# A change to a kernel

A Trainium2 kernel in raw Bass. Each change is traced through the code before it is run; then its result is given, and at the end why.

## The inputs

The reference program's inputs, by name, type and shape:

~~~text
L0_attn_a_x: float32 [1, 2048, 128]
L0_attn_a_w_qkv: float32 [384, 128]
L0_attn_a_w_out: float32 [128, 128]
L0_attn_b_ln_scale: float32 [128]
L0_attn_b_ln_bias: float32 [128]
L0_attn_b_Wq: float32 [128, 1024]
L0_attn_b_Wkv: float32 [128, 512]
L0_attn_b_qn_scale: float32 [64]
L0_attn_b_qn_bias: float32 [64]
L0_attn_b_kn_scale: float32 [64]
L0_attn_b_kn_bias: float32 [64]
L0_attn_b_Wout: float32 [1024, 128]
L0_ffn_Wqkv: float32 [6, 128, 3072]
L0_ffn_q_scale: float32 [6, 64]
L0_ffn_k_scale: float32 [6, 64]
L0_ffn_Wo: float32 [6, 1024, 128]
L0_ffn_ln_g: float32 [6, 128]
L0_ffn_ln_b: float32 [6, 128]
L0_ffn_W1: float32 [6, 128, 682]
L0_ffn_b1: float32 [6, 682]
L0_ffn_W2: float32 [6, 341, 128]
L0_ffn_b2: float32 [6, 128]
~~~

## The kernel

This version passes the check below. Parts that the changes do not touch are left out, as marked.

~~~python
from contextlib import ExitStack
import numpy as np
import concourse.bass as bass
from concourse import mybir
F32 = mybir.dt.float32
F32R = mybir.dt.float32r
BF16 = mybir.dt.bfloat16
ALU = mybir.AluOpType
ACT = mybir.ActivationFunctionType
AX = mybir.AxisListType
S = 2048
D = 128
NCH = S // 128
NB = S // 512
DEPTH = 6
H, DH = 16, 64
# ... lines 17 to 20 left out
AH = 8
START = 1
NEG = -1.0e30
def shape_constants():
# ... lines 25 to 38 left out
    half = np.arange(0, DH, 2, dtype=f)
# ... lines 40 to 46 left out
    scale = base[None, :] ** power[:, None]
# ... lines 48 to 58 left out
    cols = [hi_q * 1.0 - lo_q, lo_q * 1.0, hi_k * 1.0 - lo_k, lo_k * 1.0,
            ((r == 24) | (r == 25)) * 1.0,
            np.where(i < 64, 1.0, -1.0), np.where(i < 64, 0.0, 1.0)]
    parts["rows"] = np.stack(cols, 1).astype(f)
    parts["sum_rows"] = ((i[:, None] // 32 == i[None, :] // 32) & (i[:, None] % 32 == 8)).astype(f)
    at, place = 0, {}
# ... lines 65 to 68 left out
def build(nc, A, out, place, stages=("A", "S0", "B", "S1")):
    n_const = A["shape_constants"].shape[1]
    ctx = ExitStack()
    with ctx:
        def sem(name):
            return ctx.enter_context(nc.semaphore(name))
        def sb(name, shape, dt=F32, at=ctx):
            return at.enter_context(nc.sbuf_tensor(name, shape, dt))
        consts = sb("consts", [128, n_const])
        def const(name):
            a, n = place[name]
            return consts[:, a:a + n]
        ident = const("ident")
        ident_b = sb("ident_b", [128, 128], BF16)
        mask_qk = sb("mask_qk", [128, 128], BF16)
        mask_kq = sb("mask_kq", [128, 128], BF16)
# ... lines 85 to 87 left out
        XM = sb("XM", [128, S])
# ... lines 89 to 91 left out
        normed = sb("normed", [128, S])
# ... lines 93 to 95 left out
        slot = [ctx.enter_context(nc.psum_tensor(f"slot{i}", [128, 1024], F32)) for i in range(4)]
        rows_dram = nc.dram_tensor("rows_dram", (2, 64, 128), F32).ap()
        B_RING = 4
        mem = ExitStack()
        x_nat = sb("x_nat", [128, NCH, D], F32, mem)
        wqkv_nat = sb("wqkv_nat", [128, 3, D], F32, mem)
        wout_nat = sb("wout_nat", [128, D], F32, mem)
        wq_rows = sb("wq_rows", [128, 16, 32], F32, mem)
        wk_rows = sb("wk_rows", [128, 16, 32], F32, mem)
# ... lines 105 to 126 stand in the diff
        mem = ExitStack()
        b_wq = sb("b_wq", [128, INNER], F32, mem)
        b_wkv = sb("b_wkv", [128, 512], F32, mem)
        b_wout = sb("b_wout", [128, 8, D], F32, mem)
        b_wmean = sb("b_wmean", [128, 20], F32, mem)
        b_cols = sb("b_cols", [128, 6], F32, mem)
        z2 = XA[:, 1:S + 1]
# ... lines 134 to 151 left out
        mem = ExitStack()
# ... lines 153 to 187 left out
        names = ("consts_in x_in wa_in setup_pool setup_dve setup_act xm_done "
# ... lines 189 to 194 left out
                 "gate_mm gelu_done hid_done w2_mm f_done stack_in stack_out "
                 "tr_x tr_wo wa_rows a_w a_qk a_round a_scaled a_split a_v a_vsb a_s1 a_max a_comb a_neg a_nt "
                 "a_hi a_lo a_dma a_s a_exp a_pv a_osb a_bc a_inv a_on a_y a_yadd "
# ... lines 198 to 205 stand in the diff
        block = ctx.enter_context(nc.Block())
        def pe_mean(pe, o, src):
            pe.matmul(o[:, 0:512], const("centre128"), src, start=True, stop=True).then_inc(s["ln_mean"], 1)
# ... lines 209 to 262 left out
        def dve_affine(dve, idx, dst, g, bias):
            def finish(b, c, r):
                cols = slice(b * 512, b * 512 + 512)
                dve.tensor_tensor(dst[:, cols], c, r, ALU.mult).then_inc(s["ln_half"], 1)
# ... lines 267 to 270 left out
        def dve_plain(dve, idx, dst):
            def finish(b, c, r):
                dve.tensor_tensor(dst[:, b * 512:b * 512 + 512], c, r, ALU.mult).then_inc(s["ln_half"], 1)
                dve.wait_ge(s["ln_half"], START + idx * NB + b + 1)
                dve.sem_inc(s["ln_done"], 1)
# ... lines 276 to 308 left out
        def sp_stack(sp, call):
# ... lines 310 to 348 left out
            def window_values(g, c):
                par = c % 2
                sp.wait_ge(s["v_sb"], START + g + c + 1)
                sp.sem_inc(s["passed"], 1)
# ... lines 353 to 552 left out
                    pe.sem_inc(s["passed"], 1)
# ... lines 554 to 624 left out
        def act_stack(act, call):
# ... lines 626 to 635 left out
            def step(layer, g, f, k, lo, hi):
# ... lines 637 to 735 left out
                if b is not None:
# ... lines 737 to 739 left out
                    act.activation(normed[:, 0:512], normed[:, 0:512], ACT.Identity, scale=ffn_cols[:, 0:1],
                                   bias=ffn_cols[:, 1:2]).then_inc(s["ln_done"], 1)
# ... lines 742 to 745 left out
        def pool_stack(pool, call):
# ... lines 747 to 752 left out
            def sin_half(i, c, done):
                src = raw[i].rearrange("p (h x d) -> p h x d", h=H, x=2)
# ... lines 755 to 812 left out
        def dve_stack(dve, call):
            n0 = norms_before(call)
            names_of = ("rot_q_cos", "rot_q_sin", "rot_k_cos", "rot_k_sin")
            def heads(a):
# ... lines 817 to 828 left out
            def step(layer, g, f, k, lo, hi):
# ... lines 830 to 883 left out
                if c is not None:
                    dve.wait_ge(s["y_mm"], START + g + c + 1)
                    t0 = (c % NCH) * 128
                    for p, o in ((slice(0, 64), 0), (slice(64, 128), 1)):
                        dve.tensor_tensor(XB[p, t0 + o:t0 + o + 128], XA[p, t0 + o:t0 + o + 128],
                                          slot[2][p, 512:640], ALU.add).then_inc(s["xb_done"], 1)
                b = at.block(7)
                if b is not None:
                    dve.wait_ge(s["ln_bc"], START + n0 + f + b + 1)
                    dve.wait_ge(s["ln_centred"], START + n0 + f + b + 1)
                    dve.wait_ge(s["value_mm"], START + 3 * (f + b))
# ... lines 895 to 900 left out
                if c is not None:
                    dve.wait_ge(s["k_evac"], START + g + c + 1)
                    dve.tensor_reduce(norm2[1][:, :], heads(sq[1][:, :]), AX.X, ALU.add).then_inc(s["ck_done"], 1)
# ... lines 904 to 925 left out
                if b is not None:
                    if b % NB == 0:
                        dve.wait_ge(s["b2_in"], START + 16 * (layer + DEPTH * call + b // NB + 1))
                    dve.wait_ge(s["w2_mm"], START + f + b + 1)
                    t0 = (b % NB) * 512
                    for p, o in ((slice(0, 64), 0), (slice(64, 128), 1)):
                        cols = slice(t0 + o, t0 + o + 512)
                        dve.scalar_tensor_tensor(out=XA[p, cols], in0=slot[3][p, 512:1024], scalar=ffn_cols[p, 2:3],
                                                 in1=XB[p, cols], op0=ALU.add, op1=ALU.add).then_inc(s["f_done"], 1)
# ... lines 935 to 943 left out
                if c is not None:
                    dve.wait_ge(s["xh_done"], START + g + c + 1)
                    dve.tensor_tensor(x_lo[c % 4][:, :], XA[:, c * 128:c * 128 + 128], x_hi[c % 4][:, :].bitcast(F32),
                                      ALU.subtract).then_inc(s["xc_done"], 1)
                c = at.chunk(4)
                if c is not None:
# ... lines 950 to 952 left out
                    dve.tensor_tensor(Os[:, :].rearrange("p (j x d) -> p j x d", x=2, d=DH),
                                      slot[1][:, :].rearrange("p (x j k) -> p j x k", x=2, k=64),
                                      row_inv[:, :].rearrange("p (j x) -> p j x", x=2).unsqueeze(3)
                                      .to_broadcast([128, 8, 2, DH]), ALU.mult).then_inc(s["on_done"], 1)
            def hide(layer, f, b, nth):
                j, a, m = VALUE_TILES[nth]
                if nth == 0 and b % NB == 0:
                    dve.wait_ge(s["value_b_in"], START + 48 * (layer + DEPTH * call + b // NB + 1))
# ... lines 961 to 963 left out
                dve.wait_ge(s["value_mm"], START + 3 * (f + b) + nth + 1)
                dve.scalar_tensor_tensor(out=hidden[0:m, j, :], in0=VALUE[j][0:m, :], scalar=b1[0:m, 0, j:j + 1],
                                         in1=gate[0:m, j, :], op0=ALU.add, op1=ALU.mult).then_inc(s["hid_done"], 1)
            dve.wait_ge(s["stack_in"], START + NB * (call + 1) * 2)
            dve.wait_ge(s["scales_in"], START + 96 * ((DEPTH + 1) * call + 1))
            for i, name in enumerate(names_of):
                dve.tensor_tensor(rot[i][:, :].rearrange("p (c d) -> p c d", d=DH),
                                  const(name).rearrange("p (c d) -> p c d", d=DH),
                                  qk_scales[:, i:i + 1, :].to_broadcast([128, NCH, DH]), ALU.mult)\
                   .then_inc(s["tables_done"], 1)
            read_steps(dve, call, step, 11)
            for b in range(NB):
                dve.wait_ge(s["f_done"], START + 2 * (BLOCKS * (call + 1) - NB + b + 1))
                for p, o in ((slice(0, 64), 0), (slice(64, 128), 1)):
                    dve.tensor_tensor(XM[p, b * 512:b * 512 + 512], XM[p, b * 512:b * 512 + 512],
# ... lines 979 to 988 stand in the diff
            sp.dma_start(wqkv_nat[:, :, :], A["w_qkv"].rearrange("(c p) d -> p c d", p=128)).then_inc(s["wa_in"], 16)
            sp.dma_start(wout_nat[:, :], A["w_out"]).then_inc(s["wa_in"], 16)
# ... lines 991 to 1000 stand in the diff
            for c in range(NCH):
                mm = pe.transpose(slot[c // 8][:, (c % 8) * 128:(c % 8) * 128 + 128], x_nat[:, c, :], ident)
            mm.then_inc(s["tr_x"], 1)
            pe.wait_ge(s["wa_in"], START + 32)
            for c in range(3):
                mm = pe.transpose(slot[2][:, c * 128:(c + 1) * 128], wqkv_nat[:, c, :], ident)
# ... lines 1007 to 1012 left out
        def act_setup(act):
            act.wait_ge(s["tr_x"], START + 1)
            for i in range(2):
                act.activation(XM[:, i * 1024:(i + 1) * 1024], slot[i][:, :], ACT.Copy).then_inc(s["setup_act"], 1)
            act.wait_ge(s["tr_wo"], START + 1)
            act.activation(wout_rows[:, :, :].rearrange("p g n -> p (g n)"), slot[3][:, 0:512], ACT.Copy)\
               .then_inc(s["setup_act"], 1)
        def dve_setup(dve):
# ... lines 1021 to 1027 stand in the diff
            dve.wait_ge(s["setup_dve"], START + 1)
            dve.wait_ge(s["wa_in"], START + 32)
            dve.tensor_copy(wout_pad[:, :, 0:AH], wout_nat[:, :].rearrange("p (h d) -> p h d", d=AH))\
               .then_inc(s["wa_rows"], 1)
            dve.wait_ge(s["consts_in"], START + 16)
            dve.tensor_copy(ident_b[:, :], ident)
            dve.tensor_copy(mask_qk[:, :], const("mask_qk"))
            dve.tensor_copy(mask_kq[:, :], const("mask_kq"))
# ... lines 1036 to 1038 left out
            wt = slot[2][:, 0:384].rearrange("p (c h d) -> p c h d", c=3, d=AH)
            for rep in range(3):
                rows = slice(AH * rep, AH * rep + AH)
                dve.tensor_scalar(wq_rows[:, :, rows], wt[:, 0], AH ** -0.5, None, ALU.mult)
# ... lines 1043 to 1239 stand in the diff
                eng.wait_ge(s["setup_act"], START + 3)
                eng.wait_ge(s["setup_dve"], START + 3)
            else:
# ... lines 1243 to 1249 left out
        def dve_into(dve, call):
            n = ln_into(call)
            xm_ready(dve, call)
            def finish(b, c, r):
# ... lines 1254 to 1258 left out
                dve.sem_inc(s["ln_half"], 1)
                dve.sem_inc(s["ln_done"], 1)
# ... lines 1261 to 1264 left out
        def sp_grouped(sp):
# ... lines 1266 to 1275 left out
            for m in range(PAIRS * NB):
                par, b, side = m // NB % 2, m % NB, m % 2
                sp.wait_ge(s["b_his"], START + m + 1)
                sp.sem_inc(s["passed"], 1)
# ... lines 1280 to 1284 left out
                sp.sem_inc(s["passed"], 1)
# ... lines 1286 to 1333 left out
        def pe_head(pe, head, o):
            kind, i, b = head
# ... lines 1336 to 1359 left out
        def act_head_high(act, head):
            kind, i, b = head
# ... lines 1362 to 1379 left out
                pool.sem_inc(s["passed"], 1)
# ... lines 1381 to 1394 left out
        def dve_head_low(dve, head):
            kind, i, b = head
# ... lines 1397 to 1409 left out
        def pe_max_unit(pe, pair, n, o):
            i, hh, u = n // 4, n // 2 % 2, n % 2
            par, kv = pair % 2, pair // 2 % 2
# ... lines 1413 to 1426 left out
        def pe_beside(pe, p, n):
# ... lines 1428 to 1430 left out
            last = NB * p + w - 1
# ... lines 1432 to 1474 left out
            if k == 14 and v:
                if first:
                    pe.wait_ge(s["ln_half"], norms_to(first))
                kv, half = v
# ... lines 1479 to 1491 left out
        def project(pe, last):
            pe.wait_ge(s["b_on"], START + last + 1)
            pe.wait_ge(s["b_invd"], START + 4 * (last + 1))
            pe.matmul(HEAD, b_wout[:, last // NB, :], Ob[:, :], start=True, stop=True).then_inc(s["b_y"], 1)
        def pe_grouped(pe):
# ... lines 1497 to 1520 left out
            def scores(p, n):
                at = B_UNITS * p + n
                qb, k, par, kv = n // 16, n % 16, p % 2, p // 2 % 2
                if at >= 2:
                    pe.wait_ge(s["b_exp"], START + at - 1)
                if k == 0:
                    pe.wait_ge(s["b_dma"], START + 64 * (NB * p + qb + 1))
                o = slot[n % 2]
                for hh in range(2):
                    pe.matmul(o[:, 512 * hh:512 * hh + 512], KA[kv][:, 128 * k:128 * k + 128],
                              QA[par][hh][:, 512 * qb:512 * qb + 512], start=True, stop=False)
                    mm = pe.matmul(o[:, 512 * hh:512 * hh + 512], KB[kv][:, 128 * k:128 * k + 128],
                                   QB[par][hh][:, 512 * qb:512 * qb + 512], start=False, stop=True)
                mm.then_inc(s["b_s"], 1)
            def values(at):
                p, window, k = at // B_UNITS, at // 16, at % 16
                if at % B_UNITS == 0:
                    pe.wait_ge(s["b_vsb"], START + 2 * (p // 2 + 1))
                pe.wait_ge(s["b_exp"], START + at + 1)
                if k == 0:
                    pe.wait_ge(s["b_rnd"], START + window)
                for hh in range(2):
                    mm = pe.matmul(slot[3][64 * hh:64 * hh + 64, 0:512], Vb[p // 2 % 2][:, k, :],
                                   Pb[:, at % B_RING, 512 * hh:512 * hh + 512], start=(k == 0), stop=(k == 15),
                                   skip_group_check=True)
                mm.then_inc(s["b_pv"], 1)
            def sums(last):
                pe.wait_ge(s["b_psum"], START + 15 * (last + 1))
                pe.wait_ge(s["b_yadd"], START + last)
                pe.wait_ge(s["ln_half"], norms_before_window(last // NB, last % NB + 1))
                for hh in range(2):
                    mm = pe.matmul(slot[3][64 * hh:64 * hh + 64, 512:1024], ones[:, 0:64],
                                   b_sum[:, last % 2, 512 * hh:512 * hh + 512], start=True, stop=True,
                                   skip_group_check=True)
                mm.then_inc(s["b_lsum"], 1)
# ... lines 1556 to 1577 left out
        def act_beside(act, p, n, before):
# ... lines 1579 to 1591 left out
            if before and k == 14 and v:
                kv, half = v
# ... lines 1594 to 1598 left out
        def act_grouped(act):
# ... lines 1600 to 1611 left out
            def take_output(last):
                act.wait_ge(s["b_pv"], START + 16 * (last + 1))
                act.wait_ge(s["b_on"], START + last)
                act.activation(Oc[:, :], slot[3][:, 0:512], ACT.Copy).then_inc(s["b_rnd"], 1)
# ... lines 1616 to 1637 left out
                pool.sem_inc(s["passed"], 1)
# ... lines 1639 to 1643 left out
            pool.sem_inc(s["passed"], 1)
# ... lines 1645 to 1668 left out
        def dve_combine(dve, m):
            rows = slice(8 * (m % NB), 8 * (m % NB) + 8)
            dve.wait_ge(s["b_max"], START + 16 * (m + 1))
            dve.tensor_tensor(b_nmax[:, rows].rearrange("p (h i) -> p i h", h=2),
                              b_pmax[:, rows, 0].rearrange("p (i h) -> p i h", h=2),
                              b_pmax[:, rows, 1].rearrange("p (i h) -> p i h", h=2), ALU.max).then_inc(s["b_comb"], 1)
        def dve_beside(dve, p, n, before):
            k, w = n % 16, n // 16
            first, second = heads_beside(p, w)
            m, last = maxima_before(p, w), NB * p + w - 1
# ... lines 1679 to 1710 left out
        def invert(dve, last, j):
            if j == 0:
                dve.wait_ge(s["b_lsum"], START + last + 1)
            cols = slice(128 * j, 128 * j + 128)
            dve.reciprocal(b_inv[:, cols], slot[3][:, 512 + 128 * j:640 + 128 * j]).then_inc(s["b_invd"], 1)
        def scale(dve, last):
            dve.wait_ge(s["b_rnd"], START + last + 1)
            dve.wait_ge(s["b_invd"], START + 4 * (last + 1))
            dve.wait_ge(s["b_y"], START + last)
            dve.tensor_tensor(Ob[:, :], Oc[:, :], b_inv[:, :], ALU.mult).then_inc(s["b_on"], 1)
        def add(dve, last):
            dve.wait_ge(s["b_y"], START + last + 1)
            cols = block_columns(last % NB)
            dve.tensor_tensor(XM[:, cols], XM[:, cols], HEAD, ALU.add).then_inc(s["b_yadd"], 1)
# ... lines 1725 to 1773 left out
        def final_ready(eng):
# ... lines 1775 to 1780 left out
            else:
                eng.wait_ge(s["a_yadd"], START + 16)
# ... lines 1783 to 1801 left out
        def start_counts(eng, which):
            for name in names[which::5]:
                eng.sem_inc(s[name], START)
        @block.sync
        def _(sp):
# ... lines 1807 to 1820 left out
        def _(pool):
# ... lines 1822 to 1834 left out
        def _(act):
            start_counts(act, 2)
            act_setup(act)
# ... lines 1838 to 1844 stand in the diff
            if "B" in stages:
                act_grouped(act)
            if "S1" in stages:
# ... lines 1848 to 1852 left out
        def _(dve):
# ... lines 1854 to 1866 left out
        def _(pe):
# ... lines 1868 to 1902 left out
~~~

## The check

Each version is built for the chip and then run in the instruction-level simulator with its race detector on. The run must end, and the outputs must be finite and agree with the reference within bounds. A version can fail by a data race, a semaphore race, a deadlock, NaN or inf, wrong values, a read of memory that it has not written, or a refusal by the build. The simulator fills memory that was never written with NaN and refuses most reads of bytes that still belong to an earlier tile. The race detector takes semaphore waits and drains, with what follows from them, as order. Queue order serves between TensorE's matmuls and transposes, except in the row-tile case below; on another engine it does not order a compute instruction's write after an earlier compute instruction's read, whatever the distance. It also counts as data races, when nothing orders them, two engines on one PSUM bank and 32-partition quadrant, reads included; two matmuls from different row tiles of one tiling mode into one bank and quadrant; and two Pool instructions in which different Q7 cores both read or both write the same 16 partitions, the cores being counted from each operand's start partition. A wait on an engine's compute instruction covers its earlier compute instructions. Most reads of SBUF or PSUM bytes last written under another tensor's name are refused, padding included.

## Change 1, to the kernel above

~~~diff
--- before.py
+++ after.py
@@ -105,22 +105,18 @@
         wv_cols = sb("wv_cols", [128, D], F32, mem)
         wout_pad = sb("wout_pad", [128, 16, 32], F32, mem)
         wout_rows = sb("wout_rows", [128, 4, D], F32, mem)
-        gq_w = sb("gq_w", [128, D], F32, mem)
-        gk_w = sb("gk_w", [128, D], F32, mem)
-        gv_w = sb("gv_w", [128, 32], F32, mem)
-        go_w = sb("go_w", [128, D], F32, mem)
         rounded = sb("rounded", [128, 2, 1024], F32R, mem)
         scaled = sb("scaled", [128, 2, 1024], F32, mem)
-        QT = sb("QT", [128, S], F32R, mem)
-        KT = sb("KT", [128, S], F32R, mem)
-        V4 = sb("V4", [128, NCH, 4, 32], F32, mem)
-        part_max = sb("part_max", [128, 64, 2], F32, mem)
-        neg_max = sb("neg_max", [128, 128], F32, mem)
-        neg_hi = sb("neg_hi", [64, 128], F32R, mem)
-        neg_lo = sb("neg_lo", [64, 128], F32R, mem)
+        QT = [sb(f"QT{i}", [128, S], F32R, mem) for i in range(2)]
+        KT = [sb(f"KT{i}", [128, S], F32R, mem) for i in range(2)]
+        V4 = [sb(f"V4{i}", [128, NCH, 4, 32], F32, mem) for i in range(2)]
+        part_max = sb("part_max", [128, NCH, 4, 4], F32, mem)
+        neg_max = sb("neg_max", [128, 64], F32, mem)
+        neg_hi = sb("neg_hi", [16, 128], F32R, mem)
+        neg_lo = sb("neg_lo", [16, 128], F32R, mem)
         Pa = sb("Pa", [128, 4, 1024], F32, mem)
         Oa = sb("Oa", [128, 512], F32, mem)
-        sum_inv = sb("sum_inv", [128, 512], F32, mem)
+        sum_inv = sb("sum_inv", [128, 16], F32, mem)
         On = sb("On", [128, 512], F32, mem)
         out_nat = sb("out_nat", [128, NCH, D], F32, mem)
         mem.close()
@@ -198,8 +194,9 @@
                  "wb_in wsum_done wmean_done wcen_done wk_done wq_done wv_done wo_done b_rnd b_qhi b_qlo b_khi b_klo b_kcur b_v b_vsb "
                  "b_s1 b_max b_comb b_neg b_nt b_his b_los b_dma b_s a_rows b_rows passed b_psum b_lsum "
                  "b_exp b_pv b_invd b_on b_y b_yadd b_ones b_zero tr_out out_sb out_done "
-                 "wk_raw_in w2_in gate_b_in value_b_in ln_cols_in b2_in value_mm").split()
+                 "wk_raw_in w2_in gate_b_in value_b_in ln_cols_in b2_in value_mm a_ispread").split()
         s = {n: sem(n) for n in names}
+        SETUP_POOL = 6
         LN_A, LN_S0 = 0, int("A" in stages)
         LN_B = LN_S0 + (1 + DEPTH) * ("S0" in stages)
         LN_S1 = LN_B + 2 + 4 * 3
@@ -979,10 +976,29 @@
                                       XA[p, b * 512 + o:b * 512 + o + 512], ALU.add).then_inc(s["xm_done"], 1)
         A_PE_ROWS = 24
         XM0 = 8 * ("S0" in stages)
-        QB_UNITS = [4 * q + 4 for q in range(NB)]
-        A_UNITS = sum(QB_UNITS)
-        A_TILES = [(i, u) for i in range(NCH) for u in range(1 + (i >= 8))]
-        PER_HEAD = len(A_TILES)
+        A_GROUPS = 4
+        A_UNITS = [(qb, k) for qb in range(NB) for k in range(4 * qb + 4)]
+        A_ALL = [(g, n) for g in range(A_GROUPS) for n in range(len(A_UNITS))]
+        A_PAIRS = [("qk", 0), ("v",)]
+        for b_ in range(NB):
+            if b_:
+                A_PAIRS.append(("qk", b_))
+            A_PAIRS += [("max", i, u, hp) for i in range(4 * b_, 4 * b_ + 4) for u in range(b_ + 1) for hp in range(2)]
+        A_TILES = 2 * sum(pair[0] == "max" for pair in A_PAIRS)
+        A_TURN = {11: 0, 17: 1, 29: 2}
+        A_TURN_ALONE = {14: 0, 31: 1, 56: 2}
+        def pairs_beside(n, half):
+            at, of = 2 * n + half, 2 * len(A_UNITS)
+            return range(-(-len(A_PAIRS) * at // of), -(-len(A_PAIRS) * (at + 1) // of))
+        def tiles_before(g, j):
+            return A_TILES * g + 2 * sum(pair[0] == "max" for pair in A_PAIRS[:j])
+        def turn_beside(g, n):
+            if n == 9:
+                return NB * g + NB - 1
+            return NB * (g + 1) + A_TURN[n] if n in A_TURN and g + 1 < A_GROUPS else None
+        def turns_done(g, n):
+            return max((m for gg, x in A_ALL if (gg, x) <= (g, n) for m in (turn_beside(gg, x),) if m is not None),
+                       default=NB - 2) + 1
         def sp_setup(sp):
             sp.dma_start(consts[:, :], A["shape_constants"]).then_inc(s["consts_in"], 16)
             sp.dma_start(x_nat[:, :, :], A["x"][0].rearrange("(c p) d -> p c d", p=128)).then_inc(s["x_in"], 16)
@@ -991,10 +1007,12 @@
         def pool_setup(pool):
             pool.memset(minus_half[:, :], -0.5).then_inc(s["setup_pool"], 1)
             pool.memset(ones[:, :], 1.0).then_inc(s["setup_pool"], 1)
-            pool.memset(V4[:, :, :, :], 0.0).then_inc(s["setup_pool"], 1)
-            pool.wait_ge(s["setup_pool"], START + 3)
-            pool.memset(V4[:, :, :, 8:9], 1.0).then_inc(s["setup_pool"], 1)
+            for i in range(2):
+                pool.memset(V4[i][:, :, :, :], 0.0).then_inc(s["setup_pool"], 1)
             pool.wait_ge(s["setup_pool"], START + 4)
+            for i in range(2):
+                pool.memset(V4[i][:, :, :, 8:9], 1.0).then_inc(s["setup_pool"], 1)
+            pool.wait_ge(s["setup_pool"], START + SETUP_POOL)
         def pe_setup(pe):
             pe.wait_ge(s["consts_in"], START + 16)
             pe.wait_ge(s["x_in"], START + 16)
@@ -1021,7 +1039,6 @@
             dve.memset(wq_rows[:, :, :], 0.0)
             dve.memset(wk_rows[:, :, :], 0.0)
             dve.memset(wout_pad[:, :, :], 0.0)
-            dve.memset(part_max[:, :, :], -3.0e38)
             dve.memset(neg_max[:, :], 0.0)
             dve.memset(XA[64:128, 0:1], 0.0)
             dve.memset(XB[64:128, 0:1], 0.0).then_inc(s["setup_dve"], 1)
@@ -1043,197 +1060,281 @@
                 dve.tensor_copy(wk_rows[:, :, rows], wt[:, 1])
             dve.tensor_copy(wv_cols[:, :], slot[2][:, 256:384]).then_inc(s["setup_dve"], 1)
         def sp_first(sp):
-            with sp.Fori(0, 4) as g:
-                sp.wait_ge(s["a_hi"], START + g + 1)
+            for m in range(NB * A_GROUPS):
+                par, b, side = m // NB % 2, m % NB, m % 2
+                sp.wait_ge(s["a_hi"], START + m + 1)
                 sp.sem_inc(s["passed"], 1)
-                sp.wait_ge(s["a_lo"], START + g + 1)
+                sp.wait_ge(s["a_lo"], START + m + 1)
                 for j, src in enumerate((neg_hi, neg_lo)):
-                    sp.dma_start(rows_dram[j], src[:, :].bitcast(F32)).then_inc(s["a_rows"], 16)
-                sp.wait_ge(s["a_rows"], START + 32 * (g + 1))
+                    sp.dma_start(rows_dram[j, 16 * side:16 * side + 16, :], src[:, :].bitcast(F32))\
+                      .then_inc(s["a_rows"], 16)
+                sp.wait_ge(s["a_rows"], START + 32 * (m + 1))
+                sp.sem_inc(s["passed"], 1)
+                sp.wait_ge(s["a_dma"], START + 128 * m)
                 for hh in range(4):
                     for j in range(2):
                         r = 32 * hh + A_PE_ROWS + j
-                        sp.dma_start(QT[r:r + 1, :].bitcast(F32),
-                                     rows_dram[j:j + 1, 16 * hh:16 * hh + 16, :].rearrange("a i t -> a (i t)"))\
-                          .then_inc(s["a_dma"], 16)
+                        sp.dma_start(QT[par][r:r + 1, 512 * b:512 * b + 512].bitcast(F32),
+                                     rows_dram[j:j + 1, 16 * side + 4 * hh:16 * side + 4 * hh + 4, :]
+                                     .rearrange("a i t -> a (i t)")).then_inc(s["a_dma"], 16)
+        def pe_pair(pe, g, j):
+            kind, par = A_PAIRS[j][0], g % 2
+            last_g, last_j = (g, j - 1) if j else (g - 1, len(A_PAIRS) - 1)
+            last = A_PAIRS[last_j]
+            if kind == "max":
+                _, i, u, hp = A_PAIRS[j]
+                if last[0] != "max":
+                    pe.wait_ge(s["a_split"], START + NB * g + i // 4 + 1)
+                width = min(512, 128 * (i + 1) - 512 * u)
+                for e in range(2):
+                    if last[0] == "max":
+                        pe.wait_ge(s["a_max"], START + tiles_before(g, j) - 1 + e)
+                    elif last[0] == "v":
+                        pe.wait_ge(s["a_vsb"], START + g + 1)
+                    rows = slice(32 * (2 * hp + e), 32 * (2 * hp + e) + A_PE_ROWS)
+                    mm = pe.matmul(slot[2][:, 512 * e:512 * e + width], QT[par][rows, 128 * i:128 * i + 128],
+                                   KT[par][rows, 512 * u:512 * u + width], start=True, stop=True)
+                    if u < i // 4:
+                        mm.then_inc(s["a_s1"], 1)
+                if u == i // 4:
+                    for e in range(2):
+                        pe.matmul(slot[2][:, 512 * e + width - 128:512 * e + width], ident_b[:, :], mask_qk[:, :],
+                                  start=False, stop=True, skip_group_check=True).then_inc(s["a_s1"], 1)
+            else:
+                if last_g >= 0:
+                    if last[0] == "max":
+                        pe.wait_ge(s["a_max"], START + tiles_before(g, j))
+                    else:
+                        pe.wait_ge(s["a_split"], START + NB * g + 1)
+                if kind == "qk":
+                    cols = slice(512 * A_PAIRS[j][1], 512 * A_PAIRS[j][1] + 512)
+                    for e, w in enumerate((wq_rows, wk_rows)):
+                        mm = pe.matmul(slot[2][:, 512 * e:512 * e + 512],
+                                       w[:, 4 * g:4 * g + 4, :].rearrange("p h r -> p (h r)"), normed[:, cols],
+                                       start=True, stop=True)
+                    mm.then_inc(s["a_qk"], 1)
+                else:
+                    for k in range(NCH):
+                        mm = pe.matmul(slot[2][:, 32 * k:32 * k + 32], normed[:, k * 128:k * 128 + 128],
+                                       wv_cols[:, 32 * g:32 * g + 32], start=True, stop=True)
+                    mm.then_inc(s["a_v"], 1)
+        def pe_turn(pe, m):
+            pe.wait_ge(s["a_comb"], START + m + 1)
+            pe.transpose(slot[3][0:16, 512:640], neg_max[:, 16 * (m % NB):16 * (m % NB) + 16], ident)\
+              .then_inc(s["a_nt"], 1)
         def pe_first(pe):
             pe_norm(pe, LN_A, lambda b: XM[:, b * 512:b * 512 + 512],
                     lambda b: (pe.wait_ge(s["setup_act"], START + 3), pe.wait_ge(s["setup_dve"], START + 3),
-                               pe.wait_ge(s["setup_pool"], START + 4)))
+                               pe.wait_ge(s["setup_pool"], START + SETUP_POOL)))
             pe.wait_ge(s["ln_done"], START + NB)
-            with pe.Fori(0, 4) as g:
-                pe.wait_ge(s["a_w"], START + g + 1)
-                for b in range(NB):
-                    if b == 3:
-                        pe.wait_ge(s["a_yadd"], START + 4 * g)
-                    for i, w in enumerate((gq_w, gk_w)):
-                        mm = pe.matmul(slot[b][:, i * 512:(i + 1) * 512], w[:, :], normed[:, b * 512:b * 512 + 512],
-                                       start=True, stop=True)
-                    mm.then_inc(s["a_qk"], 1)
-                pe.wait_ge(s["a_split"], START + 4 * g + 1)
-                for k in range(NCH):
-                    mm = pe.matmul(slot[0][:, 32 * k:32 * k + 32], normed[:, k * 128:k * 128 + 128], gv_w[:, :],
+            for j in range(len(A_PAIRS)):
+                if j in A_TURN_ALONE:
+                    if A_TURN_ALONE[j]:
+                        pe.wait_ge(s["a_lo"], START + A_TURN_ALONE[j])
+                    pe_turn(pe, A_TURN_ALONE[j])
+                pe_pair(pe, 0, j)
+            def scores(at, half):
+                g, n = A_ALL[at]
+                qb, k = A_UNITS[n]
+                c0, par = max(0, 128 * (k - 4 * qb)), g % 2
+                if at:
+                    pe.wait_ge(s["a_exp"], START + 2 * at + half - 1)
+                if k == 0 and half == 0:
+                    pe.wait_ge(s["a_dma"], START + 128 * (NB * g + qb + 1))
+                o = slot[half]
+                for e in range(2):
+                    hh = 2 * half + e
+                    rows = slice(32 * hh, 32 * hh + A_PE_ROWS + 2)
+                    mm = pe.matmul(o[:, 512 * e + c0:512 * e + 512], KT[par][rows, 128 * k:128 * k + 128],
+                                   QT[par][rows, 512 * qb + c0:512 * qb + 512], start=True, stop=True)
+                if k >= 4 * qb:
+                    for e in range(2):
+                        mm = pe.matmul(o[:, 512 * e + c0:512 * e + c0 + 128], ident_b[:, :], mask_kq[:, :],
+                                       start=False, stop=True, skip_group_check=True)
+                mm.then_inc(s["a_s"], 1)
+            def values(at):
+                g, n = A_ALL[at]
+                qb, k = A_UNITS[n]
+                c0 = max(0, 128 * (k - 4 * qb))
+                if n == 0:
+                    pe.wait_ge(s["a_vsb"], START + g + 1)
+                pe.wait_ge(s["a_exp"], START + 2 * at + 2)
+                if k == 0:
+                    pe.wait_ge(s["a_osb"], START + NB * g + qb)
+                for hh in range(4):
+                    mm = pe.matmul(slot[3][32 * hh:32 * hh + 32, c0:512], V4[g % 2][:, k, hh, :],
+                                   Pa[:, (2 * at + hh // 2) % 4, 512 * (hh % 2) + c0:512 * (hh % 2) + 512],
+                                   start=(k == 0), stop=(k >= 4 * qb), skip_group_check=True)
+                mm.then_inc(s["a_pv"], 1)
+            def sums(last):
+                pe.wait_ge(s["a_osb"], START + last + 1)
+                pe.wait_ge(s["a_yadd"], START + last)
+                heads = const("sum_rows").rearrange("p (h r) -> p h r", r=32)[:, :, 0]
+                for c in range(4):
+                    mm = pe.matmul(slot[3][:, 512 + 4 * c:516 + 4 * c], Oa[:, 128 * c:128 * c + 128], heads,
                                    start=True, stop=True)
-                mm.then_inc(s["a_v"], 1)
-                pe.wait_ge(s["a_vsb"], START + g + 1)
-                pe.wait_ge(s["a_split"], START + 4 * g + 4)
-                n = 0
-                for hh in range(4):
-                    rows = slice(32 * hh, 32 * hh + A_PE_ROWS)
-                    for i, u in A_TILES:
-                        if n >= 4:
-                            pe.wait_ge(s["a_max"], START + 4 * PER_HEAD * g + n - 3)
-                        width = min(1024, 128 * (i + 1) - 1024 * u)
-                        last = 128 * (i + 1) - 1024 * u <= 1024
-                        for a in range(0, width, 512):
-                            m = min(512, width - a)
-                            diag = last and a + m == width
-                            mm = pe.matmul(slot[n % 4][:, a:a + m], QT[rows, 128 * i:128 * i + 128],
-                                           KT[rows, 1024 * u + a:1024 * u + a + m], start=True, stop=True)
-                            if diag:
-                                mm = pe.matmul(slot[n % 4][:, width - 128:width], ident_b[:, :], mask_qk[:, :],
-                                               start=False, stop=True, skip_group_check=True)
-                        mm.then_inc(s["a_s1"], 1)
-                        n += 1
-                pe.wait_ge(s["a_neg"], START + g + 1)
-                pe.transpose(slot[0][:, 0:128], neg_max[:, :], ident).then_inc(s["a_nt"], 1)
-                pe.wait_ge(s["a_dma"], START + 128 * (g + 1))
-                units = [(qb, k) for qb in range(NB) for k in range(QB_UNITS[qb])]
-                def scores(n):
-                    qb, k = units[n]
-                    c0 = max(0, 128 * (k - 4 * qb))
-                    for half in range(2):
-                        h2 = 2 * n + half
-                        if h2 >= 3:
-                            pe.wait_ge(s["a_exp"], START + 2 * A_UNITS * g + h2 - 2)
-                        for e in range(2):
-                            hh = 2 * half + e
-                            rows = slice(32 * hh, 32 * hh + A_PE_ROWS + 2)
-                            diag = k >= 4 * qb
-                            o = slot[h2 % 3]
-                            mm = pe.matmul(o[:, 512 * e + c0:512 * e + 512], KT[rows, 128 * k:128 * k + 128],
-                                           QT[rows, 512 * qb + c0:512 * qb + 512], start=True, stop=True)
-                            if diag:
-                                mm = pe.matmul(o[:, 512 * e + c0:512 * e + c0 + 128], ident_b[:, :], mask_kq[:, :],
-                                               start=False, stop=True, skip_group_check=True)
-                        mm.then_inc(s["a_s"], 1)
-                def values(n):
-                    qb, k = units[n]
-                    c0 = max(0, 128 * (k - 4 * qb))
-                    pe.wait_ge(s["a_exp"], START + 2 * A_UNITS * g + 2 * n + 2)
-                    if k == 0:
-                        pe.wait_ge(s["a_osb"], START + 4 * g + qb)
+                mm.then_inc(s["a_bc"], 1)
+            def spread(last):
+                pe.wait_ge(s["a_inv"], START + last + 1)
+                for c in range(4):
                     for hh in range(4):
-                        mm = pe.matmul(slot[3][32 * hh:32 * hh + 32, c0:512], V4[:, k, hh, :],
-                                       Pa[:, (2 * n + hh // 2) % 4, 512 * (hh % 2) + c0:512 * (hh % 2) + 512],
-                                       start=(k == 0), stop=(k >= 4 * qb), skip_group_check=True)
-                    mm.then_inc(s["a_pv"], 1)
-                def sums(qb):
-                    pe.wait_ge(s["a_osb"], START + 4 * g + qb + 1)
-                    pe.wait_ge(s["a_yadd"], START + 4 * g + qb)
-                    pe.matmul(slot[3][:, 512:1024], const("sum_rows"), Oa[:, :], start=True, stop=True)\
-                      .then_inc(s["a_bc"], 1)
-                def project(qb):
-                    pe.wait_ge(s["a_on"], START + 4 * g + qb + 1)
-                    pe.matmul(slot[3][:, 512:1024], go_w[:, :], On[:, :], start=True, stop=True)\
-                      .then_inc(s["a_y"], 1)
-                scores(0)
-                for n, (qb, k) in enumerate(units):
-                    if n + 1 < len(units):
-                        scores(n + 1)
-                    values(n)
-                    if qb >= 1 and k == 1:
-                        sums(qb - 1)
-                    if qb >= 1 and k == 5:
-                        project(qb - 1)
-                sums(NB - 1)
-                project(NB - 1)
+                        at = 4 * c + hh
+                        mm = pe.matmul(slot[3][32 * hh:32 * hh + 32, 512 + 128 * c:640 + 128 * c],
+                                       sum_inv[:, at:at + 1].to_broadcast([128, 32]), ident, start=True, stop=True)
+                mm.then_inc(s["a_ispread"], 1)
+            def project(last):
+                pe.wait_ge(s["a_on"], START + last + 1)
+                pe.matmul(slot[3][:, 512:1024], wout_rows[:, last // NB, :], On[:, :], start=True, stop=True)\
+                  .then_inc(s["a_y"], 1)
+            scores(0, 0)
+            scores(0, 1)
+            for at, (g, n) in enumerate(A_ALL):
+                qb, k = A_UNITS[n]
+                last, turned = NB * g + qb - 1, turn_beside(g, n)
+                for half in range(2):
+                    if at + 1 < len(A_ALL):
+                        scores(at + 1, half)
+                    if half:
+                        values(at)
+                        if k == 1 and last >= 0:
+                            pe.wait_ge(s["a_lo"], START + turns_done(g, n))
+                            sums(last)
+                        if k == 2 and last >= 0:
+                            spread(last)
+                        if k == 3 and last >= 0:
+                            project(last)
+                        if turned is not None:
+                            pe.wait_ge(s["a_yadd"], START + max(last + 1, 0))
+                            pe.wait_ge(s["a_lo"], START + turned)
+                            pe_turn(pe, turned)
+                    if g + 1 < A_GROUPS:
+                        for j in pairs_beside(n, half):
+                            pe_pair(pe, g + 1, j)
+            sums(NB * A_GROUPS - 1)
+            spread(NB * A_GROUPS - 1)
+            project(NB * A_GROUPS - 1)
+        def act_pair(act, g, j):
+            kind = A_PAIRS[j][0]
+            if kind == "qk":
+                b = A_PAIRS[j][1]
+                m = NB * g + b
+                act.wait_ge(s["a_qk"], START + m + 1)
+                act.wait_ge(s["a_split"], START + max(m - 1, 0))
+                act.activation(rounded[:, b % 2, :], slot[2][:, :], ACT.Copy).then_inc(s["a_round"], 1)
+                act.wait_ge(s["a_round"], START + m + 1)
+                act.activation(scaled[:, b % 2, 0:512], rounded[:, b % 2, 0:512].bitcast(F32), ACT.Copy,
+                               scale=const("rows")[:, 0:1])
+                act.activation(scaled[:, b % 2, 512:1024], rounded[:, b % 2, 512:1024].bitcast(F32),
+                               ACT.Identity, scale=const("rows")[:, 2:3], bias=const("rows")[:, 4:5])\
+                   .then_inc(s["a_scaled"], 1)
+            if kind == "v":
+                act.wait_ge(s["a_v"], START + g + 1)
+                act.activation(V4[g % 2][:, :, :, 0:AH].rearrange("p k h d -> p (k h) d"),
+                               slot[2][:, 0:512].rearrange("p (x d) -> p x d", d=AH), ACT.Copy)\
+                   .then_inc(s["a_vsb"], 1)
+        def act_turn(act, m):
+            act.wait_ge(s["a_nt"], START + m + 1)
+            act.wait_ge(s["a_rows"], START + 32 * m)
+            act.activation(neg_hi[:, :], slot[3][0:16, 512:640], ACT.Copy, scale=-1.0).then_inc(s["a_hi"], 1)
         def act_first(act):
-            act.wait_ge(s["setup_pool"], START + 4)
+            act.wait_ge(s["setup_pool"], START + SETUP_POOL)
             act_norm(act, LN_A)
-            with act.Fori(0, 4) as g:
-                for b in range(NB):
-                    act.wait_ge(s["a_qk"], START + 4 * g + b + 1)
-                    act.activation(rounded[:, b % 2, :], slot[b][:, :], ACT.Copy).then_inc(s["a_round"], 1)
-                    act.wait_ge(s["a_round"], START + 4 * g + b + 1)
-                    act.wait_ge(s["a_split"], START + 4 * g + (b - 1 if b >= 2 else 0))
-                    act.activation(scaled[:, b % 2, 0:512], rounded[:, b % 2, 0:512].bitcast(F32), ACT.Copy,
-                                   scale=const("rows")[:, 0:1])
-                    act.activation(scaled[:, b % 2, 512:1024], rounded[:, b % 2, 512:1024].bitcast(F32),
-                                   ACT.Identity, scale=const("rows")[:, 2:3], bias=const("rows")[:, 4:5])\
-                       .then_inc(s["a_scaled"], 1)
-                act.wait_ge(s["a_v"], START + g + 1)
-                act.wait_ge(s["a_pv"], START + A_UNITS * g)
-                act.activation(V4[:, :, :, 0:AH].rearrange("p k h d -> p (k h) d"),
-                               slot[0][:, 0:512].rearrange("p (x d) -> p x d", d=AH), ACT.Copy)\
-                   .then_inc(s["a_vsb"], 1)
-                act.wait_ge(s["a_nt"], START + g + 1)
-                act.wait_ge(s["a_dma"], START + 128 * g)
-                act.activation(neg_hi[:, :], slot[0][0:64, 0:128], ACT.Copy).then_inc(s["a_hi"], 1)
-                units = [(qb, k) for qb in range(NB) for k in range(QB_UNITS[qb])]
-                def take_output(qb):
-                    act.wait_ge(s["a_pv"], START + A_UNITS * g + sum(QB_UNITS[:qb + 1]))
-                    act.wait_ge(s["a_on"], START + 4 * g + qb)
-                    act.activation(Oa[:, :], slot[3][:, 0:512], ACT.Copy).then_inc(s["a_osb"], 1)
-                for n, (qb, k) in enumerate(units):
-                    c0 = max(0, 128 * (k - 4 * qb))
-                    for half in range(2):
-                        h2 = 2 * n + half
-                        act.wait_ge(s["a_s"], START + 2 * A_UNITS * g + h2 + 1)
-                        if n >= 2:
-                            act.wait_ge(s["a_pv"], START + A_UNITS * g + n - 1)
-                        act.activation(Pa[:, h2 % 4, :].rearrange("p (e q) -> p e q", e=2)[:, :, c0:512],
-                                       slot[h2 % 3][:, :].rearrange("p (e q) -> p e q", e=2)[:, :, c0:512],
-                                       ACT.Exp).then_inc(s["a_exp"], 1)
-                    if qb >= 1 and k == 0:
-                        take_output(qb - 1)
-                take_output(NB - 1)
+            for j in range(len(A_PAIRS)):
+                if j in A_TURN_ALONE:
+                    act_turn(act, A_TURN_ALONE[j])
+                act_pair(act, 0, j)
+            def take_output(last):
+                act.wait_ge(s["a_pv"], START + len(A_UNITS) * (last // NB) + sum(4 * q + 4 for q in range(last % NB + 1)))
+                act.wait_ge(s["a_on"], START + last)
+                act.activation(Oa[:, :], slot[3][:, 0:512], ACT.Copy).then_inc(s["a_osb"], 1)
+            for at, (g, n) in enumerate(A_ALL):
+                qb, k = A_UNITS[n]
+                c0 = max(0, 128 * (k - 4 * qb))
+                for half in range(2):
+                    act.wait_ge(s["a_s"], START + 2 * at + half + 1)
+                    if at >= 2:
+                        act.wait_ge(s["a_pv"], START + at - 1)
+                    act.activation(Pa[:, (2 * at + half) % 4, :].rearrange("p (e q) -> p e q", e=2)[:, :, c0:512],
+                                   slot[half][:, :].rearrange("p (e q) -> p e q", e=2)[:, :, c0:512],
+                                   ACT.Exp).then_inc(s["a_exp"], 1)
+                    if half:
+                        if k == 0 and at:
+                            take_output(NB * g + qb - 1)
+                        if turn_beside(g, n) is not None:
+                            act_turn(act, turn_beside(g, n))
+                    if g + 1 < A_GROUPS:
+                        for j in pairs_beside(n, half):
+                            act_pair(act, g + 1, j)
+            take_output(NB * A_GROUPS - 1)
+        def dve_pair(dve, g, j):
+            kind, par = A_PAIRS[j][0], g % 2
+            if kind == "qk":
+                b = A_PAIRS[j][1]
+                cols = slice(b * 512, b * 512 + 512)
+                dve.wait_ge(s["a_scaled"], START + NB * g + b + 1)
+                dve.scalar_tensor_tensor(out=QT[par][:, cols], in0=slot[2][:, 0:512], scalar=const("rows")[:, 1:2],
+                                         in1=scaled[:, b % 2, 0:512], op0=ALU.mult, op1=ALU.add)
+                dve.scalar_tensor_tensor(out=KT[par][:, cols], in0=slot[2][:, 512:1024],
+                                         scalar=const("rows")[:, 3:4], in1=scaled[:, b % 2, 512:1024],
+                                         op0=ALU.mult, op1=ALU.add).then_inc(s["a_split"], 1)
+            if kind == "max":
+                _, i, u, hp = A_PAIRS[j]
+                width = min(512, 128 * (i + 1) - 512 * u)
+                for e in range(2):
+                    dve.wait_ge(s["a_s1"], START + tiles_before(g, j) + e + 1)
+                    dve.tensor_reduce(part_max[:, i, 2 * hp + e, u:u + 1], slot[2][:, 512 * e:512 * e + width],
+                                      AX.X, ALU.max).then_inc(s["a_max"], 1)
+        def dve_combine(dve, m):
+            b = m % NB
+            ends = max(j for j, pair in enumerate(A_PAIRS) if pair[0] == "max" and pair[1] // 4 == b) + 1
+            dve.wait_ge(s["a_max"], START + tiles_before(m // NB, ends))
+            dve.tensor_reduce(neg_max[:, 16 * b:16 * b + 16].rearrange("p (h i) -> p i h", h=4),
+                              part_max[:, 4 * b:4 * b + 4, :, 0:b + 1], AX.X, ALU.max).then_inc(s["a_comb"], 1)
+        def dve_turn(dve, m):
+            dve.wait_ge(s["a_hi"], START + m + 1)
+            dve.scalar_tensor_tensor(out=neg_lo[:, :], in0=slot[3][0:16, 512:640], scalar=-1.0,
+                                     in1=neg_hi[:, :].bitcast(F32), op0=ALU.mult, op1=ALU.subtract)\
+               .then_inc(s["a_lo"], 1)
         def dve_first(dve):
             dve.wait_ge(s["setup_act"], START + 2)
             dve_norm(dve, LN_A, 1e-5, dve_plain(dve, LN_A, normed))
             dve.wait_ge(s["setup_act"], START + 3)
             dve.wait_ge(s["setup_dve"], START + 3)
-            with dve.Fori(0, 4) as g:
-                dve.wait_ge(s["a_y"], START + 4 * g)
-                dve.tensor_copy(gq_w[:, :], wq_rows[:, :, :].rearrange("p h r -> p (h r)")[:, bass.ds(g * 128, 128)])
-                dve.tensor_copy(gk_w[:, :], wk_rows[:, :, :].rearrange("p h r -> p (h r)")[:, bass.ds(g * 128, 128)])
-                dve.tensor_copy(gv_w[:, :], wv_cols[:, bass.ds(g * 32, 32)])
-                dve.tensor_copy(go_w[:, :], wout_rows[:, :, :].rearrange("p g n -> p (g n)")[:, bass.ds(g * 128, 128)])\
-                   .then_inc(s["a_w"], 1)
-                for b in range(NB):
-                    dve.wait_ge(s["a_scaled"], START + 4 * g + b + 1)
-                    cols = slice(b * 512, b * 512 + 512)
-                    dve.scalar_tensor_tensor(out=QT[:, cols], in0=slot[b][:, 0:512], scalar=const("rows")[:, 1:2],
-                                             in1=scaled[:, b % 2, 0:512], op0=ALU.mult, op1=ALU.add)
-                    dve.scalar_tensor_tensor(out=KT[:, cols], in0=slot[b][:, 512:1024], scalar=const("rows")[:, 3:4],
-                                             in1=scaled[:, b % 2, 512:1024], op0=ALU.mult, op1=ALU.add)\
-                       .then_inc(s["a_split"], 1)
-                n = 0
-                for hh in range(4):
-                    for i, u in A_TILES:
-                        width = min(1024, 128 * (i + 1) - 1024 * u)
-                        dve.wait_ge(s["a_s1"], START + 4 * PER_HEAD * g + n + 1)
-                        dve.tensor_reduce(part_max[:, 16 * hh + i, u:u + 1], slot[n % 4][:, 0:width], AX.X, ALU.max)\
-                           .then_inc(s["a_max"], 1)
-                        n += 1
-                dve.wait_ge(s["a_max"], START + 4 * PER_HEAD * (g + 1))
-                dve.wait_ge(s["a_nt"], START + g)
-                dve.tensor_tensor(neg_max[:, 0:64], part_max[:, :, 0], part_max[:, :, 1], ALU.max)\
-                   .then_inc(s["a_comb"], 1)
-                dve.wait_ge(s["a_comb"], START + g + 1)
-                dve.tensor_scalar(neg_max[:, 0:64], neg_max[:, 0:64], -1.0, None, ALU.mult).then_inc(s["a_neg"], 1)
-                dve.wait_ge(s["a_hi"], START + g + 1)
-                dve.tensor_tensor(neg_lo[:, :], slot[0][0:64, 0:128], neg_hi[:, :].bitcast(F32), ALU.subtract)\
-                   .then_inc(s["a_lo"], 1)
-                for qb in range(NB):
-                    dve.wait_ge(s["a_bc"], START + 4 * g + qb + 1)
-                    dve.reciprocal(sum_inv[:, :], slot[3][:, 512:1024]).then_inc(s["a_inv"], 1)
-                    dve.wait_ge(s["a_inv"], START + 4 * g + qb + 1)
-                    dve.tensor_tensor(On[:, :], Oa[:, :], sum_inv[:, :], ALU.mult).then_inc(s["a_on"], 1)
-                    dve.wait_ge(s["a_y"], START + 4 * g + qb + 1)
-                    cols = slice(qb * 512, qb * 512 + 512)
-                    dve.tensor_tensor(XM[:, cols], XM[:, cols], slot[3][:, 512:1024], ALU.add)\
-                       .then_inc(s["a_yadd"], 1)
+            for j in range(len(A_PAIRS)):
+                if j in A_TURN_ALONE:
+                    dve_combine(dve, A_TURN_ALONE[j])
+                    dve_turn(dve, A_TURN_ALONE[j])
+                dve_pair(dve, 0, j)
+            def invert(last):
+                dve.wait_ge(s["a_bc"], START + last + 1)
+                dve.reciprocal(sum_inv[:, :], slot[3][:, 512:528]).then_inc(s["a_inv"], 1)
+            def scale(last):
+                dve.wait_ge(s["a_ispread"], START + last + 1)
+                dve.tensor_tensor(On[:, :], Oa[:, :], slot[3][:, 512:1024], ALU.mult).then_inc(s["a_on"], 1)
+            def add(last):
+                dve.wait_ge(s["a_y"], START + last + 1)
+                cols = slice(512 * (last % NB), 512 * (last % NB) + 512)
+                dve.tensor_tensor(XM[:, cols], XM[:, cols], slot[3][:, 512:1024], ALU.add).then_inc(s["a_yadd"], 1)
+            for at, (g, n) in enumerate(A_ALL):
+                qb, k = A_UNITS[n]
+                last, turned = NB * g + qb - 1, turn_beside(g, n)
+                for half in range(2):
+                    if half:
+                        if k == 1 and last >= 0:
+                            invert(last)
+                        if k == 2 and last >= 0:
+                            scale(last)
+                        if k == 3 and last >= 0:
+                            add(last)
+                        if turned is not None:
+                            dve_combine(dve, turned)
+                            dve_turn(dve, turned)
+                    if g + 1 < A_GROUPS:
+                        for j in pairs_beside(n, half):
+                            dve_pair(dve, g + 1, j)
+            invert(NB * A_GROUPS - 1)
+            scale(NB * A_GROUPS - 1)
+            add(NB * A_GROUPS - 1)
         def xm_ready(eng, call):
             if call == 0:
                 eng.wait_ge(s["a_yadd"], START + (16 if "A" in stages else 0))
@@ -1838,7 +1939,7 @@
             if "A" in stages:
                 act_first(act)
             if "S0" in stages:
-                act.wait_ge(s["setup_pool"], START + 4)
+                act.wait_ge(s["setup_pool"], START + SETUP_POOL)
                 act_norm(act, LN_S0)
                 act.wait_ge(s["stack_out"], START + 1)
                 act_stack(act, 0)
~~~

### Trace

1. Hunks in order.
   - Tensors: `gq_w`, `gk_w`, `gv_w` and `go_w` go. `QT`, `KT` and `V4` become pairs. `part_max` becomes [128,16,4,4], `neg_max` [128,64], `neg_hi/lo` [16,128] and `sum_inv` [128,16].
   - Names: `a_ispread` is appended and `SETUP_POOL = 6` is defined.
   - Schedule: `A_UNITS` becomes a list of units, and `A_ALL`, `A_PAIRS`, `A_TURN`, `A_TURN_ALONE`, `pairs_beside`, `tiles_before`, `turn_beside` and `turns_done` are added.
   - `pool_setup`: four V4 memsets. `dve_setup`: the `part_max` memset goes.
   - `sp_first`: 16 turns over `rows_dram`, `a_rows`, `a_dma`.
   - Stage A on PE, ACT and DVE is rewritten around helpers `pe_pair`, `pe_turn`, `act_pair`, `act_turn`, `dve_pair`, `dve_combine`, `dve_turn`. `slot[2]` serves pairs, `slot[0..1]` scores, `slot[3]` values plus bank 7 work.
   - The ACT block waits for `SETUP_POOL`.

2. Space. QT, KT and V4 add 8 KiB each, 24 KiB in all, and about 3.5 KiB goes away with the `g*_w` tensors and `sum_inv`. The listed stage A tensors come to roughly 115 KB. The permanent ones are partly left out, so no total can be formed; nothing printed points to an overflow.

3. Pool setup. The increments are 2 + 2 = 4, then `wait_ge(START + 4)`, then 2 more = 6 = `SETUP_POOL`. Each V4[i] column 8 is written after its zero fill. The count closes.

4. Pair counts. There are 80 max pairs, 4 qk and 1 v, so 85 pairs, and `A_TILES` = 160. Block ends are 10, 27, 52, 85. Alone turns at j = 14, 31, 56 lie past 10, 27, 52. Beside turns at n = 11, 17, 29 have 25, 38, 63 pairs behind them, enough for blocks 0, 1, 2. The n = 9 turn takes block 3 of the current group. Turns run 0 to 15 in order.

5. `slot[2]` reuse. Is a bank overwritten before DVE has read it? For a max pair after a max pair, tile e waits `a_max >= START + tiles_before(g, j) - 1 + e`. With T tiles before, the previous user of bank e is tile T-2+e, whose count is T-1+e, so the bank is free. After v, `a_vsb >= START + g + 1` frees it; after qk, `a_split` does. DVE reads bank e only after the mask matmul of that bank increments `a_s1`.

6. Removed `part_max` memset. Combining block b reads `0:b + 1`, and tiles write u = 0..i//4 = b, so every byte read has a writer.

7. Score and value side. `scores(at, half)` waits `a_exp >= START + 2*at + half - 1`, which is the exp of unit at-1 in the same slot. Each bank keeps one row tile. `Pa` buffer reuse waits `a_pv >= START + at - 1`. V4[g%2] for g+2 is written behind `a_v`, whose matmuls follow the last `values` of g on PE. These close.

8. Bank 7. `sums` puts 16 columns at 512:528. Column 32h of `sum_rows` selects row 32h+8, so the result is [t, 4c+h]. `spread` computes a broadcast `sum_inv` column transposed times `ident`, giving row vector inv[t] on 32 partitions. The chain `a_bc`, `a_inv`, `a_ispread`, `a_on`, `a_y`, `a_yadd` alternates PE and DVE. Turns wait `a_yadd` and `a_lo`, and `sums` waits `a_lo >= START + turns_done`. At (1,1) that is 7, and turn 6 stands at (0,29), earlier. It closes.

9. SP. Per turn, two stores give 32 on `a_rows` and eight loads give 128 on `a_dma`; `wait_ge(a_dma, START + 128 * m)` separates turns. The DRAM side alternates, and side reuse at m+2 follows the wait of m+1. Rows 4hh..4hh+4 match the `(h i)` order of `neg_max`.

10. Who runs turn 0 on DVE? `dve_first` at j = 14 calls `dve_combine(dve, 0)`. The new definition, at eight spaces inside `build`, waits `a_max >= START + 16` and increments `a_comb`. Is that name unique? An unchanged line further down, after `act_grouped`, reads `def dve_combine(dve, m):`, also at eight spaces, hence in the same function scope of `build`. Its body is `dve.wait_ge(s["b_max"], START + 16 * (m + 1))`, then a `tensor_tensor` into `b_nmax` with `.then_inc(s["b_comb"], 1)`. `with ctx:` opens no new scope.

11. When is the name looked up? `dve_first` is only defined at its place; engine bodies such as `act_first(act)` are called inside the `@block` functions near the end. By then the second `def` has rebound `dve_combine`. A nested function reads the enclosing variable at call time, so `dve_first` reaches the stage B version. The signatures are equal (`dve, m`), so Python raises nothing, and `b_nmax` and `b_pmax` are defined before the block.

12. Run it. After pairs 0..13, DVE waits `b_max >= START + 16` for m = 0. `b_max` belongs to stage B's maxima (its printed companions are `b_comb` and `b_nmax`), and the lines that increment it are left out. Stage B follows stage A on each engine's queue, as the ACT block shows with `act_first` before `act_grouped`. Thus the count stays at START. On PE, `pe_turn(pe, 0)` waits `a_comb >= START + 1`, and the only increment of `a_comb` past START is in the shadowed definition. ACT waits `a_nt >= START + 1` and SP waits `a_hi >= START + 1`. Nothing releases any of them.

13. Could something fail before this? The first 14 pairs use only `slot[2]`, QT[0], KT[0] and V4[0], covered in steps 3 and 5. The stage B combine never issues its read of `b_pmax`, because the wait in front of it does not pass; so an unwritten or foreign read does not come first.

14. Weighing. The dataflow written for stage A holds together, but its combine is never emitted, since a later function of the same name replaces it. The stall holds on every schedule and arrives at the first turn. The forecast is a hang: DVE on `b_max`, PE on `a_comb`, with ACT and SP behind them.

Verdict before the run: it deadlocks (chance of passing: 3 in 100).

### Result

The version deadlocked.

~~~text
DeadlockException: Deadlock detected!
simulate(): machine quiescent with 59 timeline(s) still parked — deadlock:
  core 0 I-17961: parked on SemWait { wait: SyncWait { sync_type: semaphore, id: 218, ant_name: Some("b_max"), wait_mode: sem_ge_imm, wait_value: Some(17), wait_reg: None }, receive_overhead_ns: 7 }
  core 0 I-29013: parked on SemWait { wait: SyncWait { sync_type: semaphore, id: 186, ant_name: Some("a_comb"), wait_mode: sem_ge_imm, wait_value: Some(2), wait_reg: None }, receive_overhead_ns: 29 }
[cut]
~~~

## Trying a fix

Steps 10 to 12 found it. `b_max` at 17 is `START + 16 * (m + 1)` for `m = 0` from the later `dve_combine`; `a_comb` at 2 is the first `pe_turn`. The rest is cut. Stage A needs a name of its own at the definition and both calls.

~~~diff
--- before.py
+++ after.py
@@ -1285,5 +1285,5 @@
                     dve.tensor_reduce(part_max[:, i, 2 * hp + e, u:u + 1], slot[2][:, 512 * e:512 * e + width],
                                       AX.X, ALU.max).then_inc(s["a_max"], 1)
-        def dve_combine(dve, m):
+        def dve_combine_first(dve, m):
             b = m % NB
             ends = max(j for j, pair in enumerate(A_PAIRS) if pair[0] == "max" and pair[1] // 4 == b) + 1
@@ -1303,5 +1303,5 @@
             for j in range(len(A_PAIRS)):
                 if j in A_TURN_ALONE:
-                    dve_combine(dve, A_TURN_ALONE[j])
+                    dve_combine_first(dve, A_TURN_ALONE[j])
                     dve_turn(dve, A_TURN_ALONE[j])
                 dve_pair(dve, 0, j)
@@ -1328,5 +1328,5 @@
                             add(last)
                         if turned is not None:
-                            dve_combine(dve, turned)
+                            dve_combine_first(dve, turned)
                             dve_turn(dve, turned)
                     if g + 1 < A_GROUPS:
~~~

Both stage A calls now reach the body that waits on `a_max` and increments `a_comb`, so turn 0 can pass through `a_nt`, `a_hi` and `a_lo`. Stage B keeps its own function. The patch adds no count and no space. The printed waits around `slot[2]`, bank 7 and the rows close when recounted. What remains is a second name replaced in left-out lines, or a fault after the first turn; passing is likely. Chance of passing: 86 in 100.

The patched version passed the check.

The pass confirms that the shared name was the fault and that the new stage A schedule meets the check; the patched version was not run on a chip. The patch cures the fault: stage A's combine and its increment of `a_comb` are emitted. It adds no order and gives up nothing of the change. Renaming the stage B definition and its calls would serve too, but those calls stand in left-out lines.

## Why change 1 failed

The case is decided by Python scoping, read from the printed code: both definitions are locals of `build`, and a nested function reads such a local when it is called, so the last definition serves every late call. Before the change `dve_first` computed the maximum inline, and the stage B name had no rival. The program itself lacks the increment, so a chip would hang too: the Trainium skill's page "Debugging Trainium Hangs" names an unsatisfiable set of semaphore waits as a cause (not run).

The trace in hindsight. The forecast was right. Steps 10 to 12 decided it.

Step 5 is false in "only after the mask matmul of that bank increments `a_s1`": for `u < i // 4` there is no mask, and the score matmul itself increments.

Step 7 is false in "Each bank keeps one row tile": the mask matmul into the same bank uses all 128 rows of `ident_b`.

Step 8 is false in "Turns wait `a_yadd` and `a_lo`": alone turn 0 waits for neither, and alone turns 1 and 2 wait for `a_lo` only. The `a_lo` wait that it gives to `sums` stands before the calls in the loop; the last call, after the loop, has none.

Step 13 is false in "use only `slot[2]`, QT[0], KT[0] and V4[0]": these pairs also use `normed`, the weights, `rounded`, `scaled` and `part_max`, among others.

Step 12 rested on left-out lines for the `b_max` increments and for the stage order on engines other than ACT. The pass of the patched version settles the doubt over space, and the one over the new schedule for the simulator only.

To carry over. When a change adds a nested helper to a long build function whose engine bodies run later, search the whole scope for another `def` of that name or an assignment to it. The last binding made before the calls serves all of them, and its waits and increments are the ones emitted.
